# A change to a kernel

A Trainium2 kernel in raw Bass. Each change is traced through the code before it is run; then its result is given, and at the end why.

## The inputs

From the reference program:

~~~python
kernel_name = 'mk_flamingo_gated_d4_seqx_r8_c6f1cf'
~~~

The reference program's inputs, by name, type and shape:

~~~text
x: float32 [4, 256, 128]
ctx_1024: float32 [4, 256, 128]
mask_BxSxS2_bk0: bool [4, 256, 256]
g_xattn: float32 [4]
g_ffn: float32 [4]
L0_xattn_Wq: float32 [128, 128]
L0_xattn_Wk: float32 [128, 128]
L0_xattn_Wv: float32 [128, 128]
L0_xattn_Wo: float32 [128, 128]
L0_ffn_W_Q: float32 [128, 128]
L0_ffn_W_K: float32 [128, 128]
L0_ffn_W_O: float32 [128, 128]
L0_ffn_W_inv: float32 [128, 128]
L0_ffn_V_fwd: float32 [8, 128, 64]
L0_ffn_W_fwd: float32 [8, 128, 64]
L0_ffn_U_fwd: float32 [8, 128, 64]
L0_ffn_b_fwd: float32 [8, 128]
L0_ffn_V_inv: float32 [8, 128, 64]
L0_ffn_W_inv_exp: float32 [8, 128, 64]
L0_ffn_U_inv: float32 [8, 128, 64]
L0_ffn_b_inv: float32 [8, 128]
L0_ffn_router_w1: float32 [128, 128]
L0_ffn_router_b1: float32 [128]
L0_ffn_router_w2: float32 [8, 128]
L0_ffn_router_b2: float32 [8]
L0_ffn_alpha_bi: float32 []
L0_ffn_expert_bias: float32 [8]
L1_xattn_Wq: float32 [1024, 128]
L1_xattn_Wkv: float32 [2048, 128]
L1_xattn_Wo: float32 [128, 1024]
L1_xattn_nbias: float32 [1]
L1_ffn_centroids: float32 [8, 128]
L1_ffn_gamma: float32 [8, 128]
L1_ffn_beta: float32 [8, 128]
L1_ffn_W1: float32 [8, 512, 128]
L1_ffn_b1: float32 [8, 512]
L1_ffn_W2: float32 [8, 128, 512]
L1_ffn_b2: float32 [8, 128]
L2_ffn_kernel: float32 [128, 128]
L2_ffn_bias: float32 [128]
L2_ffn_a: float32 [128, 16]
L2_ffn_b: float32 [16, 128]
L3_xattn_ln_l_w: float32 [128]
L3_xattn_ln_l_b: float32 [128]
L3_xattn_ln_c_w: float32 [128]
L3_xattn_ln_c_b: float32 [128]
L3_xattn_Wq: float32 [128, 1024]
L3_xattn_Wkv: float32 [128, 2048]
L3_xattn_Wo: float32 [1024, 128]
L3_xattn_bo: float32 [128]
L3_ffn_gate_w: float32 [8, 128]
L3_ffn_gate_k: float32 [8, 128, 512]
L3_ffn_up_k: float32 [8, 128, 512]
L3_ffn_down_k: float32 [8, 512, 128]
L3_ffn_sh_gate: float32 [128, 256]
L3_ffn_sh_up: float32 [128, 256]
L3_ffn_sh_down: float32 [256, 128]
~~~

## The kernel

This version passes the check below. Parts that the changes do not touch are left out, as marked.

~~~python
from contextlib import ExitStack
import numpy as np
import concourse.bass as bass
from concourse import mybir
F32 = mybir.dt.float32
F32R = mybir.dt.float32r
U8 = mybir.dt.uint8
ALU = mybir.AluOpType
ACT = mybir.ActivationFunctionType
AX = mybir.AxisListType
P = 128
B, S, D = 4, 256, 128
T = B * S
NT = T // P
H = 16
HALF = 512
E = 8
BLK = 32
GH = P // BLK
NG = H // GH
DH8 = D // H
DH = 64
NQ = 4
QW = 4 * DH
NKT = 4
# ... lines 26 to 48 left out
W_SH = 768
NF = 4
class Order:
    def __init__(self, eng, sem):
        self.eng, self.sem = eng, sem
        self.base, self.i, self.per, self.local = 0, None, 0, 0
    def loop(self, i, per):
        self.i, self.per, self.local = i, per, 0
    def end(self, passes):
        assert self.local == self.per, (self.local, self.per)
        self.base += passes * self.per
        self.i, self.per, self.local = None, 0, 0
    def done(self, ins):
        ins.then_inc(self.sem, 1)
        if self.i is None:
            self.base += 1
        else:
            self.local += 1
        return ins
    def wait(self):
        self.eng.wait_ge(self.sem, self.base if self.i is None else self.i * self.per + (self.base + self.local))
    def step(self, ins):
        self.done(ins)
        self.wait()
class Signal:
# ... lines 74 to 80 stand in the diff
        def sb(name, shape, dt=F32):
            return stack.enter_context(nc.sbuf_tensor(name, shape, dt))
        def sem(name):
            return stack.enter_context(nc.semaphore(name))
        sm = sb("small_operands", [P, N_SMALL])
        res = sb("residual", [P, NT, D])
        xn = sb("normed_tokens", [P, NT, D])
        xf = sb("normed_t", [P, T])
        xh = sb("normed_t_high", [P, T], F32R)
        xl = sb("normed_t_low", [P, T], F32R)
        out_t = sb("sublayer_out_t", [P, T])
        ctok = sb("context_tokens", [P, NT, D])
        ch = sb("context_t_high", [P, T], F32R)
        cl = sb("context_t_low", [P, T], F32R)
        gate = sb("tanh_gates", [P, 8])
        mask_u8 = sb("mask_bytes", [P, 2 * T], U8)
# ... lines 97 to 103 left out
        rt = sb("ln_newton", [P, NT])
# ... lines 105 to 117 left out
        ps = stack.enter_context(nc.psum_tensor("banks", [P, 8, HALF], F32))
        def bank(i, n=1):
            return ps[:, i, :] if n == 1 else ps[:, i:i + n, :].rearrange("p a b -> p (a b)")
# ... lines 121 to 145 left out
        def signals(prefix, passes, **per):
            return {k: Signal(sem(f"{prefix}_{k}"), n, passes) for k, n in per.items()}
        def splits(m):
            return m - (m > 6)
        def norm_dve_tokens(dve, order, n, src, dst, meanwhile=None):
# ... lines 151 to 163 left out
            order.step(nc.vector.tensor_tensor(rt[:, :], rs[:, :], rs[:, :], ALU.mult))
            order.step(nc.vector.tensor_tensor(rt[:, :], rt[:, :], ve[:, :], ALU.mult))
            order.step(nc.vector.tensor_scalar(rt[:, :], rt[:, :], -0.5, 1.5, ALU.mult, ALU.add))
            order.step(nc.vector.tensor_tensor(rs[:, :], rs[:, :], rt[:, :], ALU.mult))
# ... lines 168 to 173 left out
        def norm_pe(pe, n, m, src=xn):
            for h in range(2):
                for t in range(4 * h, 4 * h + 4):
                    pe.wait_ge(s_xn, NT * n + t + 1)
                    last = nc.tensor.transpose(ps[:, 6 + h, (t % 4) * P:(t % 4 + 1) * P], src[:, t, :], ident)
# ... lines 179 to 190 left out
        def norm_dve_split(dve, order, m, hi, lo, from_bank=True):
            for h in range(2):
                dve.wait_ge(s_xf, 2 * m + h + 1)
                src = bank(6 + h) if from_bank else half(xf, h)
                if not from_bank:
                    order.step(nc.vector.tensor_copy(half(hi, h), src))
                nc.vector.tensor_tensor(half(lo, h), src, half(hi, h).bitcast(F32), ALU.subtract).then_inc(s_xs, 1)
        def back_pe(pe):
            for h in range(2):
                for t in range(4):
                    last = nc.tensor.transpose(ps[:, 6 + h, t * P:(t + 1) * P],
                                               out_t[:, (4 * h + t) * P:(4 * h + t + 1) * P], ident)
                last.then_inc(s_rt, 1)
        def tokens_pe(src, w):
            for h in range(2):
                for t in range(4):
                    last = nc.tensor.matmul(ps[:, 6 + h, t * P:(t + 1) * P],
                                            src[:, (4 * h + t) * P:(4 * h + t + 1) * P], w, start=True, stop=True)
                last.then_inc(s_rt, 1)
        def back_dve(dve, order, r, n, signal=None):
            for h in range(2):
# ... lines 212 to 215 left out
                if signal is None:
                    order.done(ins)
                else:
                    ins.then_inc(signal, 1)
            if signal is None:
                order.wait()
        A = signals("a", NG, w=2, q=4, hi=4, y=4, km=8, v=2, mx=16, red=16, m2=2, mt=2, yf=2, s=8, p=8, pv=8,
                    raw=2, rt=2, att=2)
# ... lines 224 to 226 left out
        a_km = [wr[:, 3072 + 1024 * j:4096 + 1024 * j] for j in range(GH)]
# ... lines 228 to 238 left out
        def small_passes(eng, slot):
            with eng.Fori(0, NG - 2) as i:
# ... lines 241 to 246 left out
        def small_pe(pe, c, m):
            def at(i, name, k):
                pe.wait_ge(A[name].sem, A[name].at(c, i, k))
            def project(i, x, k):
# ... lines 251 to 255 left out
                mm3(bank(5), (a_wh[:, k * P:(k + 1) * P], a_wl[:, k * P:(k + 1) * P]), src).then_inc(A["q"].sem, 1)
            def maxima(i, x, n):
                t, j0 = 4 * (x % 2) + n // 2, 2 * (n % 2)
                if n == 0:
                    at(i, "km", 4 * x + 4)
                if n >= 2:
                    at(i, "red", 8 * x + n - 1)
                for j in range(j0, j0 + 2):
                    last = nc.tensor.matmul(ps[:, 6 + n % 2, (j % 2) * S:(j % 2 + 1) * S],
                                            a_y[:, t * P:(t + 1) * P], a_km[j][:, (t // 2) * S:(t // 2 + 1) * S],
                                            start=True, stop=True)
                last.then_inc(A["mx"].sem, 1)
            def maxima_back(i, x):
                at(i, "m2", x + 1)
                for t in range(4):
                    last = nc.tensor.transpose(ps[:, 6, t * P:(t + 1) * P],
                                               a_m2[:, 4 * (x % 2) + t, :, :].rearrange("p j c -> p (j c)"), ident)
                last.then_inc(A["mt"].sem, 1)
            def scores(x, u):
                b, kb = 2 * (x % 2) + u // 2, u % 2
                for j in range(GH):
                    last = nc.tensor.matmul(ps[:, 2 * (u % 2) + j // 2, (j % 2) * S:(j % 2 + 1) * S],
                                            a_km[j][:, b * S + kb * P:b * S + (kb + 1) * P],
                                            a_yf[:, b * S:(b + 1) * S], start=True, stop=True)
                last.then_inc(A["s"].sem, 1)
            def values(i, x, u):
                if u == 0:
                    at(i, "v", x + 1)
                at(i, "p", 4 * x + u + 1)
                for j in range(GH):
                    last = nc.tensor.matmul(ps[BLK * j:BLK * (j + 1), 4, (u // 2) * S:(u // 2 + 1) * S],
                                            a_vg[:, 4 * (x % 2) + u, j, :], a_p[u % 2][:, j * S:(j + 1) * S],
                                            start=u % 2 == 0, stop=u % 2 == 1)
                last.then_inc(A["pv"].sem, 1)
            def sums_back(i, x):
                at(i, "raw", x + 1)
                for t in range(4 * (x % 2), 4 * (x % 2) + 4):
                    last = nc.tensor.transpose(ps[:, 5, (t % 4) * P:(t % 4 + 1) * P],
                                               a_raw[:, t * P:(t + 1) * P], ident)
                last.then_inc(A["rt"].sem, 1)
            def slot(i, x, asking, projecting, maxing):
# ... lines 297 to 299 left out
                at(i, "yf", x + 1)
# ... lines 301 to 305 left out
                values(i, x, 0)
# ... lines 307 to 310 left out
                values(i, x, 1)
                more(5)
                scores(x, 3)
                values(i, x, 2)
                more(6)
                values(i, x, 3)
# ... lines 317 to 322 left out
                if asking:
                    at(i, "att", x + 1)
# ... lines 325 to 337 left out
        def small_act(act, c):
# ... lines 339 to 344 left out
            def at(i, name, k):
                act.wait_ge(A[name].sem, A[name].at(c, i, k))
            def high(i, x, k, used=True):
# ... lines 348 to 350 left out
                nc.scalar.activation(half(a_hi, k), bank(5), ACT.Copy).then_inc(A["hi"].sem, 1)
            def value_tiles(i, x):
                t = slice(4 * (x % 2), 4 * (x % 2) + 4)
                nc.scalar.activation(a_vg[:, t, :, 0:DH8],
                                     vsrc[:, t, bass.ds((i + x // 2) * BLK, BLK)].rearrange("p t (j d) -> p t j d", j=GH),
                                     ACT.Copy).then_inc(A["v"].sem, 1)
            def slot(i, x, asking, projecting, maxing):
                for u in range(4):
# ... lines 359 to 361 left out
                    if u >= 2:
                        at(i, "pv", 4 * x + u - 1)
                    nc.scalar.activation(a_p[u % 2], bank(2 * (u % 2), 2), ACT.Exp,
                                         scale=float(1.0 / np.sqrt(np.float32(DH8)))).then_inc(A["p"].sem, 1)
                at(i, "pv", 4 * x + 4)
                nc.scalar.activation(half(a_raw, x % 2), bank(4), ACT.Copy).then_inc(A["raw"].sem, 1)
# ... lines 368 to 384 left out
        def small_weights(dve, c, i, raw, r0, loaded=None):
            if loaded is not None:
                dve.wait_ge(loaded, 16)
            wqk = raw[:, bass.ds(i * W_A + r0, 2 * P)]
            nc.vector.tensor_copy(a_wh, wqk).then_inc(A["w"].sem, 1)
            dve.wait_ge(A["w"].sem, A["w"].at(c, i, 1))
            nc.vector.tensor_tensor(a_wl, wqk, a_wh.bitcast(F32), ALU.subtract).then_inc(A["w"].sem, 1)
        def small_dve(dve, order, c, raw, r0, before_last=None):
            def at(i, name, k):
                dve.wait_ge(A[name].sem, A[name].at(c, i, k))
            def stack(i, x, k):
                at(i, "hi", 2 * x + k + 1)
                nc.vector.scalar_tensor_tensor(out=half((a_y, a_ky)[k], x % 2), in0=half(a_hi, k).bitcast(F32),
                                               scalar=col(("lo_q", "lo_k")[k]), in1=bank(5),
                                               op0=ALU.mult, op1=ALU.add).then_inc(A["y"].sem, 1)
            def masked_keys(i, x, heads=range(GH)):
                at(i, "y", 2 * x + 2)
                for j in heads:
                    nc.vector.tensor_scalar(half(a_km[j], x % 2), half(a_ky, x % 2).bitcast(F32), col("one_rows"),
                                            col("head", j, 1), ALU.add, ALU.mult).then_inc(A["km"].sem, 1)
            def largest(i, x, n):
                t, j0 = 4 * (x % 2) + n // 2, 2 * (n % 2)
                at(i, "mx", 8 * x + n + 1)
                nc.vector.tensor_reduce(a_nm[:, t, j0:j0 + 2], bank(6 + n % 2).rearrange("p (j k) -> p j k", j=2),
                                        AX.X, ALU.max, negate=True).then_inc(A["red"].sem, 1)
            def minus(i, x):
                h = x % 2
                at(i, "red", 8 * x + 8)
                nm = a_nm[:, 4 * h:4 * h + 4, :]
                hi = a_m2[:, 4 * h:4 * h + 4, :, 24]
                lo = a_m2[:, 4 * h:4 * h + 4, :, 25]
                order.step(nc.vector.tensor_copy(hi.bitcast(F32R), nm))
                nc.vector.tensor_tensor(lo.bitcast(F32R), nm, hi, ALU.subtract).then_inc(A["m2"].sem, 1)
            def queries(i, x):
                at(i, "mt", x + 1)
                nc.vector.tensor_tensor(half(a_yf, x % 2), bank(6), half(a_y, x % 2).bitcast(F32), ALU.add)\
                    .then_inc(A["yf"].sem, 1)
            def normalise(i, x):
                at(i, "rt", x + 1)
                h = x % 2
                sums = bank(5).rearrange("p (t j c) -> p t j c", t=4, j=GH)
                rec = a_rec[:, 4 * h:4 * h + 4, :]
                order.step(nc.vector.reciprocal(rec, sums[:, :, :, DH8]))
                nc.vector.tensor_tensor(
                    a_att[:, 4 * h:4 * h + 4, bass.ds(i * BLK, BLK)].rearrange("p t (j d) -> p t j d", j=GH),
                    sums[:, :, :, 0:DH8], rec.unsqueeze(3).to_broadcast((P, 4, GH, DH8)), ALU.mult)\
                    .then_inc(A["att"].sem, 1)
            def slot(i, x, asking, projecting, maxing):
# ... lines 433 to 441 left out
                if asking and x == 1:
                    small_weights(dve, c, i + 2, raw, r0)
# ... lines 444 to 458 left out
            small_weights(dve, c, 1, raw, r0)
# ... lines 460 to 475 left out
        def small_out_pe(pe):
            pe.wait_ge(A["att"].sem, A["att"].at(0, NG, 0))
            for h in range(2):
                for t in range(4 * h, 4 * h + 4):
                    last = nc.tensor.transpose(ps[:, h, (t % 4) * P:(t % 4 + 1) * P], a_att[:, t, :], ident)
# ... lines 481 to 487 left out
        W = signals("w", NQ, w=2, qk=8, eh=12, el=12, vp=4, va=4, s=8, y=8, p=8, ps=8, pv=8, pvc=4, dn=4,
                    rec=4, rb=4, at=4, o=4, acc=4)
# ... lines 490 to 498 left out
        def wide_passes(eng, body):
            with eng.Fori(0, NQ - 1) as i:
                body(i, True)
            body(NQ - 1, False)
        def wide_pe(pe, c, m, raw, r0):
            def at(i, name, k):
                pe.wait_ge(W[name].sem, W[name].at(c, i, k))
            def project(i, k):
                p, h = k // 2 % 2, k % 2
                at(i, "w", 2 * (k // 4) + 2)
                for n in range(2):
                    w = [t[:, n * QW + p * P:n * QW + (p + 1) * P] for t in w_w]
                    src = (half(ch, h), half(cl, h)) if n else (half(xh, h), half(xl, h))
                    if n == 1 and k in (3, 4, 5):
                        at(i, "el", 3 * k)
                    mm3(bank(6 + n), w, src).then_inc(W["qk"].sem, 1)
            def value_tiles(n):
                for t in range(2):
                    tile = slice((2 * (n % 4) + t) * P, (2 * (n % 4) + t + 1) * P)
                    last = mm3(ps[:, 6 + n % 2, t * QW:(t + 1) * QW], (ch[:, tile], cl[:, tile]),
                               [v[:, 2 * QW:3 * QW] for v in w_w])
                last.then_inc(W["vp"].sem, 1)
            def scores(i, g):
                b = g % 4
                if b % 2 == 0:
                    at(i, "el", 3 * (g // 2) + 3)
                if g >= 2:
                    at(i, "y", g - 1)
                for h in range(2):
                    for kb in range(2):
                        keys = slice(b * S + kb * P, b * S + (kb + 1) * P)
                        last = mm3(ps[:, 2 * (g % 2) + h, kb * S:(kb + 1) * S], [t[:, keys] for t in w_k[h]],
                                   [t[:, b * S:(b + 1) * S] for t in w_q])
                last.then_inc(W["s"].sem, 1)
            def values(i, g):
                b, p = g % 4, g // 4
                at(i, "p", g + 1)
                if g == 0:
                    at(i, "va", 4)
                elif g % 2 == 0:
                    at(i, "pvc", g // 2)
                for kb in range(2):
                    for h in range(2):
                        last = nc.tensor.matmul(ps[DH * h:DH * (h + 1), 4, (b % 2) * S:(b % 2 + 1) * S],
                                                w_v[:, 2 * b + kb, (2 * p + h) * DH:(2 * p + h + 1) * DH],
                                                w_p[g % 3][:, (2 * h + kb) * S:(2 * h + kb + 1) * S],
                                                start=kb == 0, stop=kb == 1)
                last.then_inc(W["pv"].sem, 1)
            def denominators(i, k):
                if k:
                    at(i, "at", k)
                at(i, "ps", 2 * k + 2)
                for h in range(2):
                    for b in range(2):
                        r = BLK * (2 * h + b)
                        last = nc.tensor.matmul(ps[r:r + BLK, 5, 0:S], w_ones, w_ps[b][:, h * S:(h + 1) * S],
                                                start=True, stop=True)
                last.then_inc(W["dn"].sem, 1)
            def spread(i, k):
                at(i, "rec", k + 1)
                for b in range(2):
                    last = nc.tensor.matmul(ps[:, 5, b * S:(b + 1) * S], col("spread", b * P, P), w_rec,
                                            start=True, stop=True)
                last.then_inc(W["rb"].sem, 1)
            def output(i, k):
                at(i, "at", k + 1)
                wo = raw[:, bass.ds(i * W_B + (r0 + 3 * QW + (k // 2) * P), P)]
                for t in range(4):
                    last = nc.tensor.matmul(ps[:, 6, t * P:(t + 1) * P], w_at[:, t * P:(t + 1) * P], wo,
                                            start=True, stop=True)
                last.then_inc(W["o"].sem, 1)
            def body(i, ahead):
                for g in range(8):
                    k = g // 2
                    values(i, g)
                    if g + 2 < 8 or ahead:
                        scores(i, g + 2)
                    if g % 2 == 0:
                        if k >= 1:
                            spread(i, k - 1)
                        if k < 2 or ahead:
                            at(i, "acc", (0, 0, 1, 2)[k])
                            if k == 0:
                                at(i, "va", 4)
                            if k == 1:
                                at(i, "el", 7)
                            project(i, k + 2)
                        if g == 6 and ahead:
                            at(i, "el", 16)
                            value_tiles(4)
                    else:
                        denominators(i, k)
                        if k == 3 and ahead:
                            at(i, "el", 18)
                            value_tiles(5)
                        if k == 1:
                            at(i, "el", 10)
                        elif k == 2:
                            at(i, "acc", 1)
                            if ahead:
                                at(i, "el", 13)
                        elif k == 3:
                            at(i, "acc", 2)
                            if ahead:
                                at(i, "va", 5)
                        if k >= 1:
                            output(i, k - 1)
                at(i, "acc", 3)
# ... lines 607 to 609 left out
                if ahead:
                    at(i, "va", 6)
                    value_tiles(7)
                    at(i, "va", 7)
# ... lines 614 to 616 left out
            for n in range(4):
                if n < 2:
                    at(0, "el", (1, 3)[n])
                else:
                    at(0, "va", n - 1)
                value_tiles(n)
            at(0, "va", 4)
# ... lines 624 to 627 left out
            at(0, "el", 6)
            wide_passes(pe, body)
        def wide_act(act, c, func, bias):
            def at(i, name, k):
                act.wait_ge(W[name].sem, W[name].at(c, i, k))
            def high(i, k):
# ... lines 634 to 636 left out
                at(i, "qk", 2 * k + 1)
                nc.scalar.activation(half(w_q[0], h), bank(6), ACT.Copy).then_inc(W["eh"].sem, 1)
                at(i, "qk", 2 * k + 2)
                for j in range(2):
                    rows = slice(DH * j, DH * (j + 1))
                    nc.scalar.activation(half(w_k[j][0], h)[rows, :], ps[rows, 7, :], ACT.Copy)\
                        .then_inc(W["eh"].sem, 1)
            def sums(i, k):
                at(i, "pv", 2 * k + 2)
                if k:
                    at(i, "at", k)
                nc.scalar.activation(w_pv, bank(4), ACT.Copy).then_inc(W["pvc"].sem, 1)
            def value_tiles(i, n):
                if n >= 4:
                    at(i, "pv", 6 if n < 6 else 8)
                at(i, "vp", n + 1)
                m = n % 4
                nc.scalar.activation(w_v[:, 2 * m:2 * m + 2, :].rearrange("p t c -> p (t c)"),
                                     bank(6 + n % 2), ACT.Copy).then_inc(W["va"].sem, 1)
            def weights(i, g):
                at(i, "y", g + 1)
                p = w_p[g % 8 % 3]
                nc.scalar.activation(p, p, func, bias=bias, scale=0.125).then_inc(W["p"].sem, 1)
# ... lines 660 to 693 left out
        def wide_pool(pool, c):
            def add(i, g):
                pool.wait_ge(W["p"].sem, W["p"].at(c, i, g + 1))
                if g >= 2:
                    pool.wait_ge(W["dn"].sem, W["dn"].at(c, i, g // 2))
                v = w_p[g % 8 % 3].rearrange("p (h k q) -> p h k q", h=2, k=2)
                nc.gpsimd.tensor_tensor(w_ps[g % 2].rearrange("p (h q) -> p h q", h=2), v[:, :, 0, :],
                                        v[:, :, 1, :], ALU.add).then_inc(W["ps"].sem, 1)
# ... lines 702 to 707 left out
        def wide_weights(dve, c, i, raw, r0, loaded=None):
            if loaded is not None:
                dve.wait_ge(loaded, 16)
            qkv = raw[:, bass.ds(i * W_B + r0, 3 * QW)]
            nc.vector.tensor_copy(w_w[0], qkv).then_inc(W["w"].sem, 1)
            dve.wait_ge(W["w"].sem, W["w"].at(c, i, 1))
            nc.vector.tensor_tensor(w_w[1], qkv, w_w[0].bitcast(F32), ALU.subtract).then_inc(W["w"].sem, 1)
        def wide_dve(dve, order, c, raw, r0):
            def at(i, name, k):
                dve.wait_ge(W[name].sem, W[name].at(c, i, k))
            def low(i, k):
                h = k % 2
                at(i, "eh", 3 * k + 1)
                nc.vector.tensor_tensor(half(w_q[1], h), bank(6), half(w_q[0], h).bitcast(F32), ALU.subtract)\
                    .then_inc(W["el"].sem, 1)
                at(i, "eh", 3 * k + 3)
                for j in range(2):
                    rows = slice(DH * j, DH * (j + 1))
                    nc.vector.tensor_tensor(half(w_k[j][1], h)[rows, :], ps[rows, 7, :],
                                            half(w_k[j][0], h)[rows, :].bitcast(F32), ALU.subtract)\
                        .then_inc(W["el"].sem, 1)
            def bound(i, g):
                at(i, "s", g + 1)
                if g >= 3:
                    at(i, "ps", g - 2 if g < 8 else g - 1)
                v = w_p[g % 8 % 3].rearrange("p (h c) -> p h c", h=2)
                s = ps[:, 2 * (g % 2):2 * (g % 2) + 2, :]
# ... lines 735 to 740 left out
                ins.then_inc(W["y"].sem, 1)
            def reciprocal(i, k):
                at(i, "dn", k + 1)
                if c == 0:
                    order.step(nc.vector.tensor_scalar(w_den, ps[:, 5, 0:S], IEPS, None, ALU.add))
                    nc.vector.reciprocal(w_rec, w_den).then_inc(W["rec"].sem, 1)
                else:
                    nc.vector.reciprocal(w_rec, ps[:, 5, 0:S]).then_inc(W["rec"].sem, 1)
            def normalise(i, k):
                at(i, "rb", k + 1)
                at(i, "pvc", k + 1)
                nc.vector.tensor_tensor(w_at, w_pv, bank(5), ALU.mult).then_inc(W["at"].sem, 1)
            def add(i, k):
                at(i, "o", k + 1)
                at(i, "acc", k)
                h = k % 2
                r = xn[:, 4 * h:4 * h + 4, :].rearrange("p t d -> p (t d)")
                nc.vector.tensor_tensor(r, r, bank(6), ALU.add).then_inc(W["acc"].sem, 1)
            def body(i, ahead):
                for k in range(4):
# ... lines 761 to 768 left out
                    if k == 1 and ahead:
                        at(i, "qk", 8)
                        wide_weights(dve, c, i + 1, raw, r0)
# ... lines 772 to 780 left out
            per = 4 if c == 0 else 0
            with dve.Fori(0, NQ - 1) as i:
                order.loop(i, per)
# ... lines 784 to 802 left out
        def split_stack(order, w, at, last=False):
            hi, lo = stk[:, :, at:at + E], stk[:, :, at + E:at + 2 * E]
            order.step(nc.vector.tensor_copy(hi.bitcast(F32R), w))
            ins = nc.vector.tensor_tensor(lo.bitcast(F32R), w, hi, ALU.subtract)
# ... lines 807 to 828 left out
        def logits_pe(src, w, k):
            for t in range(NT):
                last = nc.tensor.matmul(ps[:, k, t * E:(t + 1) * E], src[:, t * P:(t + 1) * P], w, start=True, stop=True)
            last.then_inc(s_lg, 1)
        def stack_pe(pe, n):
            pe.wait_ge(s_st, n + 1)
            for t in range(NT):
                last = nc.tensor.transpose(ps[0:BLK, 6 + t // 4, (t % 4) * P:(t % 4 + 1) * P], stk[:, t, :], ident)
            last.then_inc(s_sk, 1)
        def stack_act(act, n, wt):
            act.wait_ge(s_sk, n + 1)
            nc.scalar.activation(wt[0:BLK, :], ps[0:BLK, 6:8, :].rearrange("p a b -> p (a b)"), ACT.Copy).then_inc(s_wt, 1)
        F = signals("f0", NKT, w=8, x=4, yw=4, xs=4, z=4, u=4, acc=4)
# ... lines 842 to 857 left out
        def f0_passes(eng, body):
            with eng.Fori(0, NKT - 1) as i:
                body(i, True)
            body(NKT - 1, False)
        def f0_pe(pe, m):
# ... lines 863 to 881 left out
            def at(i, name, k):
                pe.wait_ge(F[name].sem, F[name].at(0, i, k))
            def products(i, n):
# ... lines 885 to 887 left out
                if n >= 2:
                    at(i, "xs", n - 1)
                    at(i, "z", n - 1)
                q, k = ((f_q, f_k), (f_iq, f_ik))[br]
                mm3(bank(h), [v[:, 0:P] for v in f_vw[br]], [half(v, h) for v in q]).then_inc(F["x"].sem, 1)
                mm3(bank(2 + h), [v[:, P:2 * P] for v in f_vw[br]], [half(v, h) for v in k])
                nc.tensor.matmul(bank(4 + h), f_sel[br], half(f_wt, h), start=True, stop=True)\
                    .then_inc(F["yw"].sem, 1)
            def out(i, n):
                br, h = n // 2, n % 2
                at(i, "z", n + 1)
                if n >= 2:
                    at(i, "acc", n - 1)
                nc.tensor.matmul(bank(6 + h), f_u[br], f_zz[h], start=True, stop=True).then_inc(F["u"].sem, 1)
# ... lines 902 to 909 left out
            pe.wait_ge(F["acc"].sem, F["acc"].at(0, NKT, 0))
# ... lines 911 to 915 left out
        def f0_act(act):
# ... lines 917 to 927 left out
            with act.Fori(0, NKT) as i:
                for n in range(4):
                    act.wait_ge(F["x"].sem, F["x"].at(0, i, n + 1))
                    if n >= 2:
                        act.wait_ge(F["z"].sem, F["z"].at(0, i, n - 1))
                    nc.scalar.activation(f_xs[n % 2], bank(n % 2), ACT.Copy).then_inc(F["xs"].sem, 1)
# ... lines 934 to 936 left out
        def clear_pool(pool, n, t, *values):
            for v, x in values:
# ... lines 939 to 942 left out
        def f0_dve(dve, order):
# ... lines 944 to 956 left out
            for br in range(2):
# ... lines 958 to 960 left out
                src = ps[:, 6 + br, 0:NT * E].rearrange("p (t e) -> p t e", t=NT)
# ... lines 962 to 973 left out
            def at(i, name, k):
                dve.wait_ge(F[name].sem, F[name].at(0, i, k))
            def weights(i, br):
                base = i * (2 * W_F0) + (RF0 + br * W_F0)
                vw = raw_a[:, bass.ds(base, 2 * P)]
                nc.vector.tensor_copy(f_vw[br][0], vw).then_inc(F["w"].sem, 1)
                nc.vector.tensor_copy(f_u[br], raw_a[:, bass.ds(base + 2 * P, P)]).then_inc(F["w"].sem, 1)
                nc.vector.tensor_copy(f_sel[br], raw_a[:, bass.ds(base + 3 * P, P)]).then_inc(F["w"].sem, 1)
                at(i, "w", 4 * br + 1)
                nc.vector.tensor_tensor(f_vw[br][1], vw, f_vw[br][0].bitcast(F32), ALU.subtract)\
                    .then_inc(F["w"].sem, 1)
            def weigh(i, n):
                h = n % 2
                at(i, "xs", n + 1)
                at(i, "yw", n + 1)
# ... lines 989 to 991 left out
                nc.vector.tensor_tensor(f_zz[h], f_z[h], bank(4 + h), ALU.mult).then_inc(F["z"].sem, 1)
            def add(i, n):
                h = n % 2
                at(i, "u", n + 1)
                nc.vector.tensor_tensor(half(out_t, h), half(out_t, h), bank(6 + h), ALU.add)\
                    .then_inc(F["acc"].sem, 1)
# ... lines 998 to 1013 left out
            dve.wait_ge(F["acc"].sem, F["acc"].at(0, NKT, 0))
            dve.wait_ge(s_fb, 1)
            nc.vector.tensor_tensor(out_t[:, :], out_t[:, :], bank(6, 2), ALU.add).then_inc(s_fo, 1)
        G = signals("f1", E // 2, w=10, up=16, a=16, al=16, dn=16, cb=2, cc=2, t=4, acc=4)
# ... lines 1018 to 1028 left out
        def passes(eng, body):
            with eng.Fori(0, PASSES - 1) as i:
                body(i, False)
            body(PASSES - 1, True)
        def f1_shifts_pe(pe):
            pe.wait_ge(ld["f1"], 16)
            for e in range(E):
                for f in range(NF):
                    last = nc.tensor.matmul(ps[:, 4, e * NF + f:e * NF + f + 1],
# ... lines 1038 to 1040 left out
        def f1_pe(pe, m):
            pe.wait_ge(s_xf, 2 * m + 2)
            logits_pe(xf, col("centroids"), 5)
            def up(i, n):
                s, h, f = n // 8, n // 4 % 2, n % 4
                if n % 8 == 0:
                    pe.wait_ge(G["w"].sem, G["w"].at(0, i, 5 * s + 5))
                pe.wait_ge(G["a"].sem, G["a"].at(0, i, max(0, n - 2)))
                mm3(ps[:, (0, 1, 2, 7)[n % 4], :], [v[:, f * P:(f + 1) * P] for v in g_w[s % 2]],
                    (half(xh, h), half(xl, h))).then_inc(G["up"].sem, 1)
            def body(i, last_pass):
                def at(name, k):
                    pe.wait_ge(G[name].sem, G[name].at(0, i, k))
                def down(n):
                    s, h, f = n // 8, n // 4 % 2, n % 4
                    at("al", n + 1)
# ... lines 1057 to 1060 left out
                    last.then_inc(G["dn"].sem, 1)
                for n in range(16):
                    if n + 2 < 16 or not last_pass:
                        up(i, n + 2)
                    if n % 8 == 2:
                        s = n // 8
                        at("cc", s)
                        for h in range(2):
                            last = nc.tensor.matmul(bank(5 + h), g_sel[s], half(g_wt, h), start=True, stop=True)
                        last.then_inc(G["cb"].sem, 1)
                    down(n)
            pe.wait_ge(s_xs, 2 * splits(m) + 2)
            up(0, 0)
            up(0, 1)
            stack_pe(pe, 1)
            pe.wait_ge(s_wt, 2)
            passes(pe, body)
            pe.wait_ge(G["acc"].sem, G["acc"].at(0, PASSES, 0))
            back_pe(pe)
        def f1_act(act):
            softmax_act(act, 2, scale=-1.0)
            stack_act(act, 1, g_wt)
            def body(i, last_pass):
                def at(name, k):
                    act.wait_ge(G[name].sem, G[name].at(0, i, k))
                for n in range(16):
                    s, f = n // 8, n % 4
                    at("up", n + 1)
                    at("al", max(0, n - 3))
                    at("dn", max(0, n - 3))
                    b, hidden = g_b1[s][:, f:f + 1], bank((0, 1, 2, 7)[n % 4])
                    nc.scalar.activation(g_af[n % 4], hidden, ACT.Relu, bias=b).then_inc(s_act, 1)
                    nc.scalar.activation(g_a[n % 4][0], hidden, ACT.Relu, bias=b).then_inc(G["a"].sem, 1)
                    if n % 8 == 4:
                        at("cb", s + 1)
                        at("t", 2 * s)
                        nc.scalar.activation(g_cw, bank(5, 2), ACT.Copy).then_inc(G["cc"].sem, 1)
            passes(act, body)
        def f1_pool(pool):
            def body(i, last_pass):
                for n in range(4):
                    h = n % 2
                    pool.wait_ge(G["t"].sem, G["t"].at(0, i, n + 1))
                    pool.wait_ge(G["acc"].sem, G["acc"].at(0, i, max(0, n - 1)))
                    nc.gpsimd.tensor_tensor(half(out_t, h), half(out_t, h), g_t[h], ALU.add).then_inc(G["acc"].sem, 1)
            passes(pool, body)
        def f1_piece(dve, i, s, k):
# ... lines 1108 to 1111 left out
            (hi, lo), gam = g_w[s], expert("gamma", 1)
            if k == 0:
                ins = nc.vector.tensor_scalar(hi[:, 0:512], w1, gam, None, ALU.mult)
            elif k == 1:
                ins = nc.vector.tensor_copy(hi[:, 512:1024], w2)
            elif k == 2:
                dve.wait_ge(G["w"].sem, G["w"].at(0, i, 5 * s + 1))
                ins = nc.vector.scalar_tensor_tensor(out=lo[:, 0:512], in0=w1, scalar=gam,
                                                     in1=hi[:, 0:512].bitcast(F32), op0=ALU.mult, op1=ALU.subtract)
            elif k == 3:
                dve.wait_ge(G["w"].sem, G["w"].at(0, i, 5 * s + 2))
                ins = nc.vector.tensor_tensor(lo[:, 512:1024], w2, hi[:, 512:1024].bitcast(F32), ALU.subtract)
# ... lines 1124 to 1126 left out
            ins.then_inc(G["w"].sem, 1)
# ... lines 1128 to 1131 left out
        def f1_shifts_dve(dve, order):
            dve.wait_ge(s_gb, 1)
            order.step(nc.vector.tensor_copy(g_shift, ps[:, 4, 0:E * NF]))
            f1_piece(dve, 0, 0, 4)
        def f1_dve(dve, order):
            dve.wait_ge(s_lg, 3)
            order.step(nc.vector.tensor_copy(lg, ps[:, 5, 0:NT * E].rearrange("p (t e) -> p t e", t=NT)))
# ... lines 1139 to 1146 left out
            def body(i, last_pass):
                def at(name, k):
                    dve.wait_ge(G[name].sem, G[name].at(0, i, k))
                for n in range(16):
                    s, h, f = n // 8, n // 4 % 2, n % 4
                    at("a", n + 1)
                    at("dn", max(0, n - 3))
                    nc.vector.tensor_tensor(g_a[n % 4][1], g_af[n % 4], g_a[n % 4][0].bitcast(F32), ALU.subtract)\
                        .then_inc(G["al"].sem, 1)
# ... lines 1156 to 1159 left out
                    if 2 <= n % 8 <= 6 and not (s == 1 and last_pass):
                        k = n % 8 - 2
                        if k == 0:
                            at("dn", 8 * s)
                            at("cb", s)
# ... lines 1165 to 1169 left out
            def weigh(dve, i, q):
                s, h = q // 2, q % 2
                dve.wait_ge(G["dn"].sem, G["dn"].at(0, i, 4 * q + 4))
                dve.wait_ge(G["cc"].sem, G["cc"].at(0, i, s + 1))
                dve.wait_ge(G["acc"].sem, G["acc"].at(0, i, max(0, q - 1)))
                b2 = sm[:, bass.ds(i * 2 + (s + SMALL["b2"][0]), 1)]
                nc.vector.scalar_tensor_tensor(out=g_t[h], in0=bank(3 + h), scalar=b2, in1=half(g_cw, h),
                                               op0=ALU.add, op1=ALU.mult).then_inc(G["t"].sem, 1)
            passes(dve, body)
# ... lines 1179 to 1184 left out
        def quant_pe(pe):
            nc.tensor.matmul(ps[:, 4, 0:D], col("lora_a"), col("lora_b"), start=True, stop=True).then_inc(s_ql, 1)
        def quant_dve_max(dve):
            nc.vector.tensor_reduce(q_s[0][:, :], col("quant_w"), AX.X, ALU.max, apply_absolute_value=True).then_inc(s_qm, 1)
        def quant_dve(dve, order):
# ... lines 1190 to 1198 left out
            nc.vector.tensor_tensor(w, w, ps[:, 4, 0:D], ALU.add).then_inc(s_qw, 1)
        K = signals("f3", E // 2, w=10, gu=16, sg=16, a=16, ah=16, al=16, dn=16, cb=2, cc=2, t=4, acc=4)
# ... lines 1201 to 1211 left out
        def f3_pe(pe, m):
# ... lines 1213 to 1215 left out
            def up(i, n, shared=False):
                s, h, f, nf = (SHARED if shared else FULL)[n % 16]
                if h == 0 and f == 0:
                    if shared:
                        pe.wait_ge(s_kw, 2)
                    else:
                        pe.wait_ge(K["w"].sem, K["w"].at(0, i, 5 * (n // 8) + 5))
                pe.wait_ge(K["a"].sem, K["a"].at(0, i, max(0, n - 1)))
# ... lines 1224 to 1226 left out
                last.then_inc(K["gu"].sem, 1)
            def body(i, last_pass, shared):
                steps = SHARED if shared else FULL
                def at(name, k):
                    pe.wait_ge(K[name].sem, K[name].at(0, i, k))
                def down(n):
                    s, h, f, nf = steps[n]
                    at("al", n + 1)
# ... lines 1235 to 1237 left out
                    mm3(bank(4 + h), [v[:, c0:c0 + P] for v in k_w[s]], k_a[n % 2], start=f == 0, stop=f == nf - 1)\
                        .then_inc(K["dn"].sem, 1)
                for n in range(len(steps)):
                    if n + 2 < len(steps) or not shared:
                        up(i, n + 2, shared or (last_pass and n + 2 >= 16))
                    if n % 8 == 3 and not shared:
                        s = n // 8
                        at("cc", s)
                        for h in range(2):
                            last = nc.tensor.matmul(bank(6 + h), k_sel[s], half(k_wt, h), start=True, stop=True)
                        last.then_inc(K["cb"].sem, 1)
                    down(n)
            up(0, 0)
            up(0, 1)
# ... lines 1252 to 1257 left out
            pe.wait_ge(K["acc"].sem, K["acc"].at(0, PASSES, 2))
            back_pe(pe)
        def f3_act(act):
            softmax_act(act, 3)
            stack_act(act, 2, k_wt)
            def body(i, shared):
                steps = SHARED if shared else FULL
                def at(name, k):
                    act.wait_ge(K[name].sem, K[name].at(0, i, k))
                def high(n):
                    at("a", n + 1)
                    at("dn", max(0, n - 1))
                    nc.scalar.activation(k_a[n % 2][0], k_af[n % 2], ACT.Copy).then_inc(K["ah"].sem, 1)
                for n in range(len(steps)):
                    at("gu", n + 1)
                    at("a", max(0, n - 1))
                    nc.scalar.activation(k_sg[n % 2], bank(n % 2), ACT.Silu).then_inc(K["sg"].sem, 1)
                    if n >= 1:
                        high(n - 1)
                    if n % 8 == 5 and not shared:
                        s = n // 8
                        at("cb", s + 1)
                        at("t", 2 * s)
                        nc.scalar.activation(k_cw, bank(6, 2), ACT.Copy).then_inc(K["cc"].sem, 1)
# ... lines 1282 to 1286 left out
        def f3_pool(pool):
            def body(i, count):
                for n in range(count):
                    h = n % 2
                    pool.wait_ge(K["t"].sem, K["t"].at(0, i, n + 1))
                    pool.wait_ge(K["acc"].sem, K["acc"].at(0, i, max(0, n - 1)))
                    nc.gpsimd.tensor_tensor(half(out_t, h), half(out_t, h), k_t[h], ALU.add).then_inc(K["acc"].sem, 1)
# ... lines 1294 to 1296 left out
        def f3_piece(dve, i, s, k):
            w = raw_b[:, bass.ds(i * (2 * W_F3) + s * W_F3, W_F3)]
            hi, lo = k_w[s]
            c = slice(768 * (k % 2), 768 * (k % 2 + 1))
            if k < 2:
                ins = nc.vector.tensor_copy(hi[:, c], w[:, c])
            elif k < 4:
                dve.wait_ge(K["w"].sem, K["w"].at(0, i, 5 * s + k - 1))
                ins = nc.vector.tensor_tensor(lo[:, c], w[:, c], hi[:, c].bitcast(F32), ALU.subtract)
            else:
                ins = nc.vector.tensor_copy(k_sel[s], sm[:, bass.ds(i * (2 * P) + (s * P + SMALL["sel_e"][0]), P)])
            ins.then_inc(K["w"].sem, 1)
# ... lines 1309 to 1312 left out
        def f3_dve(dve, order):
            dve.wait_ge(s_lg, 4)
            order.step(nc.vector.tensor_copy(lg, ps[:, 5, 0:NT * E].rearrange("p (t e) -> p t e", t=NT)))
# ... lines 1316 to 1325 left out
            def body(i, last_pass, shared):
                steps = SHARED if shared else FULL
                def at(name, k):
                    dve.wait_ge(K[name].sem, K[name].at(0, i, k))
                def low(n):
                    at("ah", n + 1)
                    at("dn", max(0, n - 1))
                    nc.vector.tensor_tensor(k_a[n % 2][1], k_af[n % 2], k_a[n % 2][0].bitcast(F32), ALU.subtract)\
                        .then_inc(K["al"].sem, 1)
                def weigh(q):
                    h = q % 2
                    at("dn", (2 if shared else 4) * (q + 1))
                    at("acc", max(0, q - 1))
                    if shared:
                        ins = nc.vector.tensor_copy(k_t[h], bank(4 + h))
                    else:
                        at("cc", q // 2 + 1)
                        ins = nc.vector.tensor_tensor(k_t[h], bank(4 + h), half(k_cw, h), ALU.mult)
                    ins.then_inc(K["t"].sem, 1)
                for n in range(len(steps)):
                    at("sg", n + 1)
                    at("al", max(0, n - 1))
                    at("ah", max(0, n - 1))
                    nc.vector.tensor_tensor(k_af[n % 2], k_sg[n % 2], bank(2 + n % 2), ALU.mult).then_inc(K["a"].sem, 1)
                    if n >= 1:
                        low(n - 1)
                    if not shared:
# ... lines 1353 to 1355 left out
                        if 2 <= n % 8 <= 6:
                            k = n % 8 - 2
                            if k == 0:
                                at("dn", 8 * s)
                                at("cb", s)
# ... lines 1361 to 1364 left out
                            elif k < 2:
                                w = raw_b[:, E * W_F3:E * W_F3 + W_SH]
                                hi, lo = k_w[0][0][:, 0:W_SH], k_w[0][1][:, 0:W_SH]
                                if k == 0:
                                    ins = nc.vector.tensor_copy(hi, w)
                                else:
                                    dve.wait_ge(s_kw, 1)
                                    ins = nc.vector.tensor_tensor(lo, w, hi.bitcast(F32), ALU.subtract)
                                ins.then_inc(s_kw, 1)
                    elif n == 3:
                        weigh(0)
                low(len(steps) - 1)
                weigh(1 if shared else 3)
            with dve.Fori(0, PASSES - 1) as i:
                body(i, False, False)
            body(PASSES - 1, True, False)
            body(PASSES, True, True)
        def split_ctx(dve, order):
            dve.wait_ge(ld["ctx_t"], 16)
            order.step(nc.vector.tensor_copy(ch[:, :], out_t[:, :]))
            nc.vector.tensor_tensor(cl[:, :], out_t[:, :], ch[:, :].bitcast(F32), ALU.subtract).then_inc(s_ctx, 1)
        def mask_cap(dve, order):
            dve.wait_ge(ld["mask"], 16)
            order.step(nc.vector.tensor_scalar(w_floor, col("nbias"), -8.0, None, ALU.mult))
            flat_cap = raw_b[:, CAP:CAP + 2 * T]
# ... lines 1390 to 1395 stand in the diff
                sp.dma_start(dst, src).then_inc(ld[name], 16)
            load(res[:, :, :], x, "x")
            load(sm[:, :], small, "small")
            load(out_t[:, :], ctx_t, "ctx_t")
            load(raw_a[:, RA0:RA0 + NG * W_A], wa0, "a0")
            load(raw_a[:, RF0:RF0 + 2 * NKT * W_F0], wf0, "f0")
            load(mask_u8[:, :], mask, "mask")
            load(raw_b[:, RB1:RB1 + NQ * W_B], wb1, "b1")
            load(ctok[:, :, :], ctx_tok, "ctx_tok")
            load(raw_b[:, RA2:RA2 + NG * W_A], wa2, "a2")
            sp.wait_ge(A["w"].sem, A["w"].at(0, NG, 0))
            sp.wait_ge(F["w"].sem, F["w"].at(0, NKT, 0))
            load(raw_a[:, :], wf1, "f1")
            sp.wait_ge(G["w"].sem, G["w"].at(0, PASSES, 0))
            load(raw_a[:, RB3:RB3 + NQ * W_B], wb3, "b3")
            sp.wait_ge(W["acc"].sem, W["acc"].at(0, NQ, 0))
            sp.wait_ge(A["w"].sem, A["w"].at(1, NG, 0))
            load(raw_b[:, :], wf3, "f3")
            sp.wait_ge(s_res, 2)
            sp.dma_start(out, res[:, :, :]).then_inc(s_out, 16)
# ... lines 1416 to 1421 stand in the diff
            small_pool(pool, 0)
            quant_pool(pool)
            norm_pool(pool, 1)
            clear_pool(pool, 0, 3, (f_ones, 1.0), (f_wt.bitcast(F32), 0.0), (stk, 0.0))
            norm_pool(pool, 2)
            wide_pool_init(pool, 0, 2)
            wide_pool(pool, 0)
            norm_pool(pool, 3)
            clear_pool(pool, 1, 5, (g_wt.bitcast(F32), 0.0), (stk, 0.0))
            f1_pool(pool)
            small_pool(pool, 1)
            norm_pool(pool, 4)
            norm_pool(pool, 5)
            norm_pool(pool, 6)
            norm_pool(pool, 7)
            norm_pool(pool, 8)
            wide_pool_init(pool, 1, 8)
            wide_pool(pool, 1)
            norm_pool(pool, 9)
            clear_pool(pool, 2, 6, (k_wt.bitcast(F32), 0.0))
# ... lines 1442 to 1447 stand in the diff
            act.wait_ge(s_vp, 1)
            nc.scalar.activation(a_vall, bank(0, 2), ACT.Copy).then_inc(s_va, 1)
            small_act(act, 0)
            small_out_act(act)
            norm_act(act, 1, high=xh)
            f0_act(act)
            norm_act(act, 2, f32=False, high=xh)
            wide_act(act, 0, ACT.Square, col("nbias"))
            norm_act(act, 3, high=xh)
            f1_act(act)
            norm_act(act, 4, f32=False, high=xh)
            small_act(act, 1)
            norm_act(act, 5, w=col("ln_c_w"), b=col("ln_c_b"))
            norm_act(act, 6)
            norm_act(act, 7, w=col("ln_l_w"), b=col("ln_l_b"))
            wide_act(act, 1, ACT.Exp, 0.0)
            norm_act(act, 8, high=xh)
            f3_act(act)
# ... lines 1466 to 1471 stand in the diff
            norm_dve_tokens(dve, order, 0, res, xn, lambda: small_weights(dve, 0, 0, raw_a, RA0, ld["a0"]))
            norm_dve_split(dve, order, 0, xh, xl)
            split_ctx(dve, order)
            dve.wait_ge(s_gate, 1)
            small_dve(dve, order, 0, raw_a, RA0, lambda: (f0_weights(dve, order), mask_cap(dve, order)))
            quant_dve(dve, order)
            back_dve(dve, order, 0, 0)
            norm_dve_tokens(dve, order, 1, res, xn)
            norm_dve_split(dve, order, 1, xh, xl)
            f0_dve(dve, order)
            back_dve(dve, order, 1, 1)
            norm_dve_tokens(dve, order, 2, res, xn, lambda: wide_weights(dve, 0, 0, raw_b, RB1, ld["b1"]))
            norm_dve_split(dve, order, 2, xh, xl)
            order.step(nc.vector.memset(xn[:, :, :], 0.0))
            wide_dve(dve, order, 0, raw_b, RB1)
            dve.wait_ge(W["acc"].sem, W["acc"].at(0, NQ, 0))
# ... lines 1488 to 1497 left out
            dve.wait_ge(A["att"].sem, A["att"].at(1, NG, 0))
# ... lines 1499 to 1502 left out
                r = xn[:, 4 * h:4 * h + 4, :]
                order.done(nc.vector.tensor_tensor(r, bank(6 + h).rearrange("p (t d) -> p t d", t=4),
                                                   col("quant_bias").unsqueeze(1).to_broadcast((P, 4, D)), ALU.add))
            order.wait()
            tokens_in(dve, order, 5, xn)
            norm_dve_tokens(dve, order, 7, res, xn, lambda: wide_weights(dve, 1, 0, raw_a, RB3, ld["b3"]))
            norm_dve_tokens(dve, order, 8, xn, xn)
            norm_dve_split(dve, order, 7, xh, xl, False)
            order.step(nc.vector.tensor_copy(xn[:, :, :], col("bo").unsqueeze(1).to_broadcast((P, NT, D))))
            wide_dve(dve, order, 1, raw_a, RB3)
            dve.wait_ge(W["acc"].sem, W["acc"].at(1, NQ, 0))
            tokens_in(dve, order, 6, xn)
            norm_dve_tokens(dve, order, 9, res, xn, lambda: f3_first(dve))
            norm_dve_split(dve, order, 8, xh, xl)
            f3_dve(dve, order)
# ... lines 1518 to 1523 stand in the diff
            for t in range(NT):
                last = nc.tensor.matmul(ps[:, t // 4, (t % 4) * P:(t % 4 + 1) * P], out_t[:, t * P:(t + 1) * P],
                                        col("wv0"), start=True, stop=True)
            last.then_inc(s_vp, 1)
            pe.wait_ge(s_va, 1)
            pe.wait_ge(s_ctx, 1)
            small_pe(pe, 0, 0)
            quant_pe(pe)
            small_out_pe(pe)
            norm_pe(pe, 1, 1)
            f0_pe(pe, 1)
            norm_pe(pe, 2, 2)
            wide_pe(pe, 0, 2, raw_b, RB1)
            f1_shifts_pe(pe)
            norm_pe(pe, 3, 3)
# ... lines 1539 to 1578 left out
        at, width = SMALL[name]
# ... lines 1580 to 1664 left out
~~~

## The check

Each version is built for the chip and then run in the instruction-level simulator with its race detector on. The run must end, and the outputs must be finite and agree with the reference within bounds. A version can fail by a data race, a semaphore race, a deadlock, NaN or inf, wrong values, a read of memory that it has not written, or a refusal by the build. The simulator fills memory that was never written with NaN and refuses most reads of bytes that still belong to an earlier tile.

## Change 1, to the kernel above

~~~diff
--- before.py
+++ after.py
@@ -74,7 +74,7 @@
     def __init__(self, sem, per, passes):
         self.sem, self.per, self.passes = sem, per, passes
     def at(self, call, i, k):
-        return i * self.per + (call * self.per * self.passes + k)
+        return i * self.per + (call * self.per * self.passes + k + 1)
 def build(nc, x, ctx_tok, ctx_t, mask, small, wa0, wf0, wb1, wf1, wa2, wb3, wf3, out):
     stack = ExitStack()
     with stack:
@@ -1390,6 +1390,10 @@
             order.step(nc.vector.tensor_scalar(flat_cap, mask_u8[:, :], -BIG, BIG, ALU.mult, ALU.add))
             order.step(nc.vector.tensor_scalar(flat_cap, flat_cap, w_floor, None, ALU.add))
         block = stack.enter_context(nc.Block())
+        def start(eng, *uses):
+            for use, names in uses:
+                for name in names.split():
+                    eng.sem_inc(use[name].sem, 1)
         @block.sync
         def _(sp):
             def load(dst, src, name):
@@ -1416,6 +1420,7 @@
             sp.wait_ge(s_out, 16)
         @block.gpsimd
         def _(pool):
+            start(pool, (W, "ps"), (G, "acc"), (K, "acc"))
             nc.gpsimd.memset(mhalf[:, :], -0.5).then_inc(s_init, 1)
             pool.wait_ge(s_init, 1)
             norm_pool(pool, 0)
@@ -1442,6 +1447,7 @@
             f3_pool(pool)
         @block.scalar
         def _(act):
+            start(act, (A, "hi v p raw"), (F, "xs"), (W, "eh va p pvc"), (G, "a cc"), (K, "sg ah cc"))
             act.wait_ge(ld["small"], 16)
             nc.scalar.activation(gate[:, :], col("gates"), ACT.Tanh).then_inc(s_gate, 1)
             norm_act(act, 0, f32=False, high=xh)
@@ -1466,6 +1472,8 @@
         @block.vector
         def _(dve):
             order = Order(dve, s_dve)
+            start(dve, (A, "w y km red m2 yf att"), (F, "w z acc"), (W, "w el y rec at acc"), (G, "w al t"),
+                  (K, "w a al t"))
             dve.wait_ge(ld["small"], 16)
             quant_dve_max(dve)
             dve.wait_ge(ld["x"], 16)
@@ -1518,6 +1526,7 @@
             back_dve(dve, order, 4, 7, s_res)
         @block.tensor
         def _(pe):
+            start(pe, (A, "q mx mt s pv rt"), (F, "x yw u"), (W, "qk vp s pv dn rb o"), (G, "up dn cb"), (K, "gu dn cb"))
             pe.wait_ge(ld["small"], 16)
             norm_pe(pe, 0, 0)
             pe.wait_ge(ld["ctx_t"], 16)
~~~

### Trace

1. The diff, hunk by hunk.
- `Signal.at`: every returned threshold rises by one. No buffer, bank or shape changes.
- New helper `start(eng, *uses)`: one `eng.sem_inc(use[name].sem, 1)` per name.
- Pool: `start` for W ps, G acc, K acc.
- Scalar: A hi v p raw; F xs; W eh va p pvc; G a cc; K sg ah cc.
- Vector: A w y km red m2 yf att; F w z acc; W w el y rec at acc; G w al t; K w a al t.
- Tensor: A q mx mt s pv rt; F x yw u; W qk vp s pv dn rb o; G up dn cb; K gu dn cb.

2. Is any signal left without its extra count, or given two?
- A declares w q hi y km v mx red m2 mt yf s p pv raw rt att, 17 names. Starts give 4 + 7 + 6 = 17, with none repeated.
- F declares 7: 1 + 3 + 3 = 7.
- W declares 18: 1 + 4 + 6 + 7 = 18.
- G declares 9: 1 + 2 + 3 + 3 = 9.
- K declares 11: 1 + 3 + 4 + 3 = 11.

Each name appears exactly once, so each semaphore has offset one and each `at` has offset one.

3. Arithmetic, A mx: per = 16, passes NG = 4.
- Call 0, i = 0, `at(i, "mx", 8 * x + n + 1)` with x = n = 0: threshold 2, value 1 + 1 = 2 after the first matmul group.
- Middle, i = 2, x = 1, n = 3: 32 + 12 + 1 = 45, reached after 44 real increments plus the start.
- Last of call 1: 48 + 64 + 16 + 1 = 129, and the final value is 1 + 128 = 129. The same event releases each wait as before.

4. Zero-count waits now demand a real value. `at("al", max(0, n - 3))` on scalar at i = 0, n = 0 becomes G al >= 1, and `pe.wait_ge(G["a"].sem, G["a"].at(0, i, max(0, n - 2)))` becomes >= 1. Could these close a cycle? In all four starting engines `start` precedes every wait of the block, for example before `act.wait_ge(ld["small"], 16)` and before `pool.wait_ge(s_init, 1)`. The increments carry no condition, so these waits are always met.

5. SyncE has no start. It only reads: `sp.wait_ge(A["w"].sem, A["w"].at(0, NG, 0))` is 2*4 + 1 = 9. Vector gives 1 + 8. F w gives 32 + 1 = 33 against 1 + 32. `W["acc"].at(0, NQ, 0)` is 17 against 1 + 16. Reloading `raw_a` or `raw_b` therefore starts no earlier than before.

6. Do the starts come from the engine that later increments the same semaphore? Otherwise a threshold could be met by two engines' increments in either order.
- Pool: `.then_inc(W["ps"].sem, 1)` on `nc.gpsimd.tensor_tensor`, and G acc, K acc in `f1_pool`, `f3_pool`.
- Scalar: hi, v, p, raw, xs, eh, pvc, va, W p, G a and cc, and K sg, ah, cc all hang on `nc.scalar.activation`.
- Vector: A w y km red m2 yf att; F w z acc; W w el y, rec, at, acc; G al, w, t; K a, al, w, t hang on `nc.vector` instructions.
- Tensor: matmul or transpose groups carry q, mx, mt, s, pv, rt, x, yw, u, qk, vp, dn, rb, o, up, gu, cb.

K a is on vector (`k_af`), while G a is on scalar; the lists follow that difference. `small_pool` is left out, but every A signal's printed producer matches its start.

7. Can a sequencer increment overtake or be overtaken? The Trainium skill's PSUM page warns that a sequencer-only increment does not signal completion of earlier engine work. Here no engine work precedes it, and it signals none. On one stream it is handled before later instructions are dispatched, whose increments fire on completion. Thus a threshold of k + 1 always counts the start and k completions.

8. Waits bypassing `at`: printed waits on A, F, W, G, K all use `.at(...)`. `s_xf`, `s_xs`, `s_kw`, `s_wt` and the `Order` semaphore keep plain counts and receive no start. Loop waits with register i only change their constant. Left-out waits cannot be checked directly.

9. Names: `start` is defined after all five dictionaries and before the engine bodies; `start=True` in matmul calls is a keyword. No new semaphore is allocated. `sem_inc` has no data operand, so no memory rule applies.

10. The riskiest new access is a formerly trivial wait, such as scalar's G al >= 1. It closes with `start(dve, ... (G, "w al t") ...)` at the top of the vector stream, and the producer match in step 6 closes the semaphore race. No fault remains in printed lines; the forecast is a pass, with slight doubt over left-out waits and treatment of the bare increments.

Verdict before the run: it passes the check (chance of passing: 88 in 100).

### Result

The version passed the check.

## Why change 1 passed

A near version failed with a semaphore race:

~~~text
SemaphoreRace: DVE (I-1813) increments semaphore 136:a_km from 5 to 6 and is not ordered after PE (I-4506)'s wait for it >= 5, which can be met by SP (I-65) (incremented it to 1) and also by this update: on hardware the wait may pass after either.
~~~

From that version to this one:

~~~diff
--- before.py
+++ after.py
@@ -1391,4 +1391,8 @@
             order.step(nc.vector.tensor_scalar(flat_cap, flat_cap, w_floor, None, ALU.add))
         block = stack.enter_context(nc.Block())
+        def start(eng, *uses):
+            for use, names in uses:
+                for name in names.split():
+                    eng.sem_inc(use[name].sem, 1)
         @block.sync
         def _(sp):
@@ -1404,7 +1408,4 @@
             load(ctok[:, :, :], ctx_tok, "ctx_tok")
             load(raw_b[:, RA2:RA2 + NG * W_A], wa2, "a2")
-            for use in (A, F, W, G, K):
-                for signal in use.values():
-                    sp.sem_inc(signal.sem, 1)
             sp.wait_ge(A["w"].sem, A["w"].at(0, NG, 0))
             sp.wait_ge(F["w"].sem, F["w"].at(0, NKT, 0))
@@ -1420,4 +1421,5 @@
         @block.gpsimd
         def _(pool):
+            start(pool, (W, "ps"), (G, "acc"), (K, "acc"))
             nc.gpsimd.memset(mhalf[:, :], -0.5).then_inc(s_init, 1)
             pool.wait_ge(s_init, 1)
@@ -1446,4 +1448,5 @@
         @block.scalar
         def _(act):
+            start(act, (A, "hi v p raw"), (F, "xs"), (W, "eh va p pvc"), (G, "a cc"), (K, "sg ah cc"))
             act.wait_ge(ld["small"], 16)
             nc.scalar.activation(gate[:, :], col("gates"), ACT.Tanh).then_inc(s_gate, 1)
@@ -1470,4 +1473,6 @@
         def _(dve):
             order = Order(dve, s_dve)
+            start(dve, (A, "w y km red m2 yf att"), (F, "w z acc"), (W, "w el y rec at acc"), (G, "w al t"),
+                  (K, "w a al t"))
             dve.wait_ge(ld["small"], 16)
             quant_dve_max(dve)
@@ -1522,4 +1527,5 @@
         @block.tensor
         def _(pe):
+            start(pe, (A, "q mx mt s pv rt"), (F, "x yw u"), (W, "qk vp s pv dn rb o"), (G, "up dn cb"), (K, "gu dn cb"))
             pe.wait_ge(ld["small"], 16)
             norm_pe(pe, 0, 0)
~~~

The weak place is the extra count that each threshold `k + 1` needs. In the near version SP supplied it with `sp.sem_inc(signal.sem, 1)`, while DVE supplies the real counts of `a_km` through `.then_inc(A["km"].sem, 1)`. The wait `at(i, "km", 4 * x + 4)` at i = 0, x = 0 asks for 0 + 4 + 1 = 5. Five can be SP's one plus four from DVE, or five from DVE before SP has run. Nothing holds DVE's next update, 5 to 6 in the message, behind PE's wait or behind SP's increment, so the message says that the wait may pass after either engine's update.

Now `start(dve, (A, "w y km red m2 yf att"), ...)` puts the extra count at the head of the DVE stream, and the SP loop is gone. DVE is the only incrementer of `a_km`, so the fifth count is always its fourth real update. Later updates need no order after the wait.

The deciding rule is behind the message: an increment that a `>=` wait does not count, but that could also meet it in place of a counted one, must be ordered after the wait or after the updates that the wait counts. In the near version either path still leaves at least four real updates done, so stale key data looks unlikely there (not run on a chip).

The trace in hindsight. The forecast was right. Step 6 decided it: it asks whether "a threshold could be met by two engines' increments in either order" and matches each start with its producer.

Recounted: 17, 7, 18, 9 and 11 names; mx thresholds 2, 45 and 129; SP's waits 9, 33 and 17.

Step 6 rests partly on left-out lines without saying so: the body of `mm3`, on whose returned instruction q, qk, vp, x, up, W s and K dn hang, the instruction behind W y's `ins.then_inc`, those behind the `last.then_inc` of G dn and of K gu, and the last piece of G w are not printed. Step 8 admits unseen waits. The pass settles, for the checker, the doubts over those lines and over the bare increments.

To carry over. When a counting semaphore gets a starting offset, check that the extra increment comes from the same engine stream that makes all its later increments, ahead of them, or is otherwise ordered before them, as well as that the totals match the shifted thresholds.
